# A change to a kernel

A Trainium2 kernel in raw Bass. Each change is traced through the code before it is run; then its result is given, and at the end why.

## The inputs

From the reference program:

~~~python
kernel_name = 'mk_xattn_ffn_d2_seqx_r4_cd0e2e'
~~~

The reference program's inputs, by name, type and shape:

~~~text
x: float32 [16, 256, 256]
itok_S_0_31: int32 [256]
ctx_1024: float32 [16, 256, 256]
mask_1x1xSxS2_fk1: float32 [1, 1, 256, 256]
L0_ffn_w_red: float32 [256, 16]
L0_ffn_wg: float32 [8, 16]
L0_ffn_W1: float32 [8, 256, 512]
L0_ffn_b1: float32 [8, 512]
L0_ffn_W2: float32 [8, 512, 256]
L0_ffn_b2: float32 [8, 256]
L1_xattn_Wq: float32 [256, 256]
L1_xattn_bq: float32 [256]
L1_xattn_Wk: float32 [256, 256]
L1_xattn_bk: float32 [256]
L1_xattn_Wv: float32 [256, 256]
L1_xattn_bv: float32 [256]
L1_xattn_Wo: float32 [256, 256]
L1_xattn_bo: float32 [256]
L1_ffn_gate_w: float32 [1024, 256]
L1_ffn_up_w: float32 [1024, 256]
L1_ffn_down_w: float32 [256, 1024]
L1_ffn_s_in: float32 [1]
L1_ffn_s_in_down: float32 [1]
~~~

## The kernel

This version passes the check below. Parts that the changes do not touch are left out, as marked.

~~~python
from contextlib import ExitStack
import numpy as np
import concourse.bass as bass
from concourse import mybir
ALU = mybir.AluOpType
ACT = mybir.ActivationFunctionType
AX = mybir.AxisListType
F32 = mybir.dt.float32
BF16 = mybir.dt.bfloat16
F16 = mybir.dt.float16
I32 = mybir.dt.int32
I16 = mybir.dt.int16
U32 = mybir.dt.uint32
P = 128
# ... lines 15 to 26 left out
class Steps:
    def __init__(self, eng, sem):
        self.eng, self.sem, self.n, self.i, self.per, self.start = eng, sem, 0, None, 0, 0
# ... lines 30 to 35 left out
    def put(self, ins):
        ins.then_inc(self.sem, 1)
        self.n += 1
        return self.n
    def need(self, n=None):
        n = self.n if n is None else n
        self.eng.wait_ge(self.sem, n if self.i is None else self.i * self.per + n)
# ... lines 43 to 57 stand in the diff
    JU = JS // 2
    PU = P // 2
    NCH = -(-((S + E1 * (JU - 1)) // JU) // 2)
# ... lines 61 to 66 left out
    NSL = -(-((NT + E2 * (P - 1)) // P) // 8) * 8
    NG2 = NSL // 4
    NSX = NSL + 8
# ... lines 70 to 72 left out
    HD = D // NH
    VW = HD + 1
    NC4 = NH // 4
    FF = gate_w.shape[1] * P
# ... lines 77 to 81 left out
    XB = NB + 1
    NTR = NG2 // 3
    assert NG2 == 3 * NTR + 1
# ... lines 85 to 87 left out
    with es:
        def sb(name, shape, dt=F32, stack=es):
            return stack.enter_context(nc.sbuf_tensor(name, shape, dt))
        def sem(name):
            return es.enter_context(nc.semaphore(name))
        def sem2(name):
            return [sem(f"{name}{h}") for h in range(2)]
        bank = [es.enter_context(nc.psum_tensor(f"bank{i}", [P, 512], F32)) for i in range(2)]
# ... lines 96 to 98 left out
        ident = sb("ident", [P, P])
        identb = sb("identb", [P, P], BF16)
        ones = sb("ones", [P, P])
        before = sb("before", [P, P])
# ... lines 103 to 107 left out
        jslot = sb("jslot", [P, JS, NB])
# ... lines 109 to 129 left out
        boundA = sb("boundA", [P, 10])
        boundc = sb("boundc", [P, 5])
        boundm = sb("boundm", [10, 1])
# ... lines 133 to 141 stand in the diff
        neg = sb("neg", [P, 2], F32, ea)
        ohs = sb("ohs", [P, 2, E1], F32, ea)
        chki = sb("chki", [E1, 1], I32, ea)
# ... lines 145 to 176 left out
        xt = xts[:, 0]
# ... lines 178 to 194 left out
        bt = sb("bt", [1, 4, NSX], F32, ea)
        b_row = sb("b_row", [1, NSX], I32, ea)
        b_exp = sb("b_exp", [1, NSX], I32, ea)
# ... lines 198 to 204 stand in the diff
        dl = sb("dl", [P, 4, E2], F32, ea)
        th = sb("th", [P, 4, E2], F32, ea)
        num = sb("num", [P, 4, E2], F32, ea)
# ... lines 208 to 292 left out
        s_const, s_itok, s_w, s_gatew, s_zero0 = sem("s_const"), sem("s_itok"), sem("s_w"), sem("s_gatew"), sem("s_zero0")
        s_v, s_p = sem("s_v"), sem("s_p")
        s_pe0, s_dv0, s_sq0 = sem("s_pe0"), sem("s_dv0"), sem("s_sq0")
        s_tab, s_ctn = sem("s_tab"), sem2("s_ctn")
        s_gath, s_scat = [[sem(f"{n}{k}") for k in range(m)] for n, m in (("s_gath", NXG), ("s_scat", 3))]
        s_st, s_sd = sem2("s_st"), sem2("s_sd")
        s_nmr, s_xn, s_t, s_xt = sem("s_nmr"), sem("s_xn"), sem("s_t"), sem("s_xt")
        s_cen, s_gw, s_gwc, s_get, s_gex, s_eci, s_wm, s_wp = [
            sem(n) for n in ("s_cen", "s_gw", "s_gwc", "s_get", "s_gex", "s_eci", "s_wm", "s_wp")]
        s_mm, s_x1, s_oh, s_rk, s_pos = sem("s_mm"), sem("s_x1"), sem("s_oh"), sem("s_rk"), sem("s_pos")
# ... lines 303 to 310 stand in the diff
        s_cw, s_kbz = sem("s_cw"), sem("s_kbz")
        s_cx = [sem(f"s_cx{k}") for k in range(3)]
        s_csd = sem("s_csd")
        s_cb, s_cxn, s_ct, s_cxt, s_ck, s_cke, s_cq, s_cqe, s_cv, s_cve = [
            sem(n) for n in ("s_cb", "s_cxn", "s_ct", "s_cxt", "s_ck", "s_cke", "s_cq", "s_cqe", "s_cv", "s_cve")]
        s_S, s_sub, s_exp, s_pT, s_pTe, s_pv, s_cn, s_cT, s_cTe, s_wo, s_fin = [
            sem(n) for n in ("s_S", "s_sub", "s_exp", "s_pT", "s_pTe", "s_pv", "s_cn", "s_cT", "s_cTe", "s_wo", "s_fin")]
        s_add = sem("s_add")
        s_cdone = sem("s_cdone")
        s_wr = sem("s_wr")
        s_ctx, s_bnd, s_bndT, s_flag, s_vg, s_vn = [sem(n) for n in ("s_ctx", "s_bnd", "s_bndT", "s_flag", "s_vg", "s_vn")]
        n_cb, n_xn, n_ct, n_xt, n_kv, n_kb, n_q, n_qe = [sem(n) for n in ("n_cb", "n_xn", "n_ct", "n_xt", "n_kv", "n_kb", "n_q", "n_qe")]
        n_kc, n_va, n_bo = s_cke, s_cve, s_wo
        n_S, n_add, n_fo, n_sub, n_exp, n_pT, n_pTe, n_pv = [sem(n) for n in ("n_S", "n_add", "n_fo", "n_sub", "n_exp", "n_pT", "n_pTe", "n_pv")]
        n_cn, n_cT, n_cTe, n_wo, n_fin = [sem(n) for n in ("n_cn", "n_cT", "n_cTe", "n_wo", "n_fin")]
        s_wl, s_wq, s_wT, s_wTe = [sem(n) for n in ("s_wl", "s_wq", "s_wT", "s_wTe")]
        s_dst, s_dsd, s_xq, s_xqT, s_xqe, s_gm, s_um, s_sil, s_hq, s_hT, s_hTe, s_dn, s_y = [
            sem(n) for n in ("s_dst", "s_dsd", "s_xq", "s_xqT", "s_xqe", "s_gm", "s_um", "s_sil", "s_hq", "s_hT", "s_hTe",
                             "s_dn", "s_y")]
        s_h, s_gs, s_nm2, s_x4 = sem("s_h"), sem("s_gs"), sem("s_nm2"), sem("s_x4")
        s_ax, s_ah = sem("s_ax"), sem("s_ah")
        s_out = sem2("s_out")
        N_CONST = 12
        def count1(g):
            return min(4, NCH - 4 * g)
        block = es.enter_context(nc.Block())
# ... lines 337 to 343 stand in the diff
            sp.dma_start(wgT_s[:], wgT).then_inc(s_gatew, 16)
            for b0 in range(0, NB, 4):
                sp.dma_start(ctxN[:, b0:b0 + 4], ctxO[:, b0:b0 + 4]).then_inc(s_ctn[b0 // 8], 16)
            for b0 in range(0, NB, 4):
                sp.dma_start(ctxs[:, b0:b0 + 4, :, 0:S], ctxT[:, b0:b0 + 4]).then_inc(s_ctx, 16)
            sp.wait_ge(s_const, N_CONST)
# ... lines 350 to 356 stand in the diff
            sp.dma_start(WvS[:], WvT).then_inc(s_cw, 16)
            sp.dma_start(WoS[:], WoT).then_inc(s_cw, 16)
            sp.dma_start(bqS[:], bq).then_inc(s_cw, 16)
            sp.dma_start(bkS[:], bk).then_inc(s_cw, 16)
            sp.dma_start(bvS[:], bv.partition_broadcast(P)).then_inc(s_cw, 16)
            sp.dma_start(boS[:], bo.partition_broadcast(P)).then_inc(s_cw, 16)
            sp.dma_start(bvcS[:], bvc).then_inc(s_cw, 16)
            sp.dma_start(maskS[:], mask).then_inc(s_cw, 16)
# ... lines 365 to 369 left out
            for e in range(0, E2, 2):
                r = sp.value_load(zi[0:1, e:e + 1], min_val=0, max_val=E2 * R2)
                sp.dma_start(rows_d[bass.ds(r, P), :], zeros[:, 0:ROWW]).then_inc(s_zd, 16)
# ... lines 373 to 378 stand in the diff
            for u in range(2):
                sp.dma_start(row[0][:, u, :], rows_d[bass.ds(first[u], P), :]).then_inc(s_ld[0], 16)
            def load_group(g, h):
# ... lines 382 to 397 stand in the diff
            sp.wait_ge(s_bdone, 3)
            for t, n, k in [(0, 2, 0), (2, 2, 1), (4, 4, 1)] + [(t, 4, 2) for t in range(8, NTILE, 4)]:
                if t == 2:
                    sp.wait_ge(s_cx[0], 16)
                sp.dma_start(X2[:, 1 + t:1 + t + n, :], x2_d[t * P:(t + n) * P, :].rearrange("(t p) d -> p t d", p=P)).then_inc(s_cx[k], 16)
            sp.dma_start(gmx[:, 6:7], s_in.partition_broadcast(P)).then_inc(s_wl, 16)
            sp.dma_start(gmx[:, 7:8], s_in_down.partition_broadcast(P)).then_inc(s_wl, 16)
# ... lines 405 to 412 left out
        def _(pool):
# ... lines 414 to 419 left out
            pool.iota(jslot[:], pattern=[[1, JS], [0, NB]], base=0, channel_multiplier=0,
# ... lines 421 to 424 left out
            st.link(pool.memset(ident[:], 0.0))
            pool.affine_select(out=ident[:], in_=ident[:], compare_op=ALU.not_equal, fill=1.0, base=0,
# ... lines 427 to 436 left out
            pool.tensor_copy(identb[:], ident[:])
# ... lines 438 to 443 left out
            pool.memset(hid[:], 0.0)
            pool.memset(xts[:], 0.0)
            pool.memset(ctxs[:, NB:XB], 0.0).then_inc(s_const, 1)
            def gather(g):
                pool.sem_inc(s_idle, 1)
                for u in range(count1(g)):
                    pool.indirect_dma_start(xg[g % NXG][:, u, :], None, x,
                                            bass.IndirectOffsetOnAxis(ap=idxu[:, 4 * g + u:4 * g + u + 1], axis=0)).then_inc(s_gath[g % NXG], 16)
            def scatter(g):
                pool.wait_ge(s_pos, g + 1)
                pool.sem_inc(s_idle, 1)
                for u in range(count1(g)):
                    pool.indirect_dma_start(rows_d, bass.IndirectOffsetOnAxis(ap=pi[:, g % 3, u:u + 1], axis=0),
# ... lines 457 to 468 left out
            def rows_biased(g, h):
                pool.wait_ge(s_xb, g * 4 + 4)
                pool.wait_ge(s_rsc, g + 1)
                for u in range(4):
                    ex = pool.value_load(b_exp[0:1, bass.ds(g * 4 + u, 1)], min_val=0, max_val=E2 - 1)
                    if u == 0:
                        pool.sem_inc(s_idle, 1)
                    ins = pool.tensor_tensor(oT[:, u, :], b2s[:, bass.ds(ex, 1), :].rearrange("p o s -> p (o s)"),
# ... lines 477 to 479 left out
                pool.sem_inc(s_idle, 1)
                pool.tensor_tensor(row[h][:, :, 0:D], oT, row[h][:, :, 0:D], ALU.add).then_inc(s_rb, 1)
            def rows_back(g, h, us=range(4)):
                for u in us:
                    pool.wait_ge(s_x2, g * 4 + (u + 1))
                    pool.sem_inc(s_idle, 1)
                    pool.indirect_dma_start(x2_d, bass.IndirectOffsetOnAxis(ap=niU[:, h, u:u + 1], axis=0),
                                            row[h][:, u, 0:XW], None, bounds_check=NT - 1,
                                            oob_is_err=False).then_inc(s_sc2[h], 16)
# ... lines 489 to 496 left out
            for h in range(3):
                pool.wait_ge(s_sc2[h], 64 * NTR + (0 if h else 64))
# ... lines 499 to 502 left out
            def weight_scaled(k, first=False):
                if not first:
                    pool.wait_ge(s_wp, k)
                pool.sem_inc(s_idle, 1)
# ... lines 507 to 518 left out
            with pool.If(narrow == 1):
                def context(b):
                    pool.tensor_copy(nCB[:], ctxs[:, bass.ds(b, 2), :, S - KW:S].rearrange("p b c s -> p c b s")).then_inc(n_cb, 1)
                def add_rows(b, q):
                    pool.wait_ge(n_fo, b * 2 + (q + 2))
                    pool.sem_inc(s_idle, 1)
# ... lines 525 to 535 left out
                for h in range(2):
# ... lines 537 to 539 left out
                    pool.sem_inc(s_kbz, 1)
# ... lines 541 to 551 left out
                for b in range(NB - 4, NB + 1):
                    batch(b)
            with pool.Else():
                pool.sem_inc(s_cv, 1)
                with pool.Fori(0, NB) as b:
                    pool.wait_ge(s_cv, b + 1)
                    pool.tensor_copy(cb[:], ctxs[:, bass.ds(b, 1), :, 0:S].rearrange("p o c s -> p (o c) s")).then_inc(s_cb, 1)
                pool.wait_ge(s_cv, NB + 1)
# ... lines 560 to 563 left out
        def _(act):
# ... lines 565 to 569 left out
            for c in range(DC):
                ins = act.copy(ctxs[:, 0:NB, c, S:S + E2], gwp[:, c, 0:E2].unsqueeze(1).broadcast_to([P, NB, E2]))
            ins.then_inc(s_gwc, 1)
            for b in range(2):
                act.wait_ge(s_pe0, b + 6)
                act.copy(gexT[:, b, :], bank[4 + b]).then_inc(s_get, 1)
            def evacuate(g):
                for p in range(count1(g) // 2):
                    act.wait_ge(s_t, g * 2 + (p + 1))
                    for z in range(2):
                        ins = act.copy(xz[g % 2][:, 2 * p:2 * p + 2, z, :, z * PU:(z + 1) * PU],
                                       bank[p][:].rearrange("p (u c t) -> p u c t", u=2, c=DC)[..., z * PU:(z + 1) * PU])
                    ins.then_inc(s_xt, 1)
            def deviations(g, k):
                act.wait_ge(s_st[k], g + 1)
                var = row[g % 3][:, :, C_MR + 1] if k else mv[:, g % 3, :, 1]
                act.activation(var, var, ACT.Sqrt, bias=epsc[:, 0:1]).then_inc(s_sd[k], 1)
            def normalised(g):
                act.wait_ge(s_nmr, g + 1)
                for u in range(count1(g)):
                    ins = act.activation(xn0[:, u, :], xg[g % NXG][:, u, :], ACT.Identity, bias=nmr[:, g % 2, u:u + 1],
# ... lines 591 to 606 left out
            for e in range(1, E2, 2):
                r = act.value_load(zi[0:1, e:e + 1], min_val=0, max_val=E2 * R2)
                act.dma_start(rows_d[bass.ds(r, P), :], zeros[:, 0:ROWW]).then_inc(s_zd, 16)
            act.activation(tscr[:], tscr[:], ACT.Gelu)
            act.wait_ge(s_zero0, 16)
            act.wait_ge(s_btab, 1)
            first = [act.value_load(b_row[0:1, u:u + 1], min_val=0, max_val=E2 * R2) for u in range(2, 4)]
# ... lines 614 to 619 left out
                act.wait_ge(s_dl, g + 1)
                act.activation(th[:], dl[:], ACT.Tanh, scale=0.5).then_inc(s_th, 1)
            def rows_out(g):
# ... lines 623 to 653 stand in the diff
                act.wait_ge(s_cx[part], (16, 32, 16 * (NTILE // 4 - 2))[part])
                r = row_parts[part]
                act.activation(sd2[:, r], X2[:, r, D + 1], ACT.Sqrt, bias=epsc[:, 0:1]).then_inc(s_csd, 1)
# ... lines 657 to 662 left out
            def weights_out(t):
                act.wait_ge(s_wT, t + 1)
                to = (gT[:, :, 0:512], gT[:, :, 512:1024], uT[:, :, 0:512], uT[:, :, 512:1024], dT[:, :, 0:P], dT[:, :, P:2 * P])[t]
                act.copy(to, bank[(1, 6)[t % 2]][:].bitcast(BF16).rearrange("p (c o) -> p c o", c=DC if t < 4 else FT)).then_inc(s_wTe, 1)
            def tile_norm(g, g0):
                for u in range(4):
                    t = g * 4 + (u + 1)
                    ins = act.activation(x4s[g0 % 2][:, u * D:(u + 1) * D], X2[:, bass.ds(t, 1), 0:D].rearrange("p o d -> p (o d)"), ACT.Identity,
                                         bias=nm2[:, bass.ds(t, 1)], scale=rs2[:, bass.ds(t, 1)])
# ... lines 672 to 674 left out
                act.copy(xb[g0 % 2], top(x4s[g0 % 2])).then_inc(s_ax, 1)
            def done_roots(part):
                act.wait_ge(s_dst, part + 1)
                r = done_parts[part]
                act.activation(sd2[:, r], mv2[:, r, 1], ACT.Sqrt, bias=epsc[:, 0:1]).then_inc(s_dsd, 1)
# ... lines 680 to 683 left out
            narrow = act.value_load(flag[0:1, 0:1], min_val=0, max_val=1)
            with act.If(narrow == 1):
                def rows_norm(bt):
                    act.wait_ge(n_ct, bt)
                    for q in range(2):
                        t = bt * 2 + (q + 1)
                        act.activation(xn3[:, q, :], X2[:, bass.ds(t, 1), 0:D].rearrange("p o d -> p (o d)"), ACT.Identity,
                                       bias=nm2[:, bass.ds(t, 1)], scale=rs2[:, bass.ds(t, 1)]).then_inc(n_xn, 1)
                def rows_out(bt):
                    act.wait_ge(n_ct, bt + 1)
                    act.copy(xt3[:].rearrange("p c s -> p (c s)"), bank[6][:]).then_inc(n_xt, 1)
                def queries_out(bt, h):
                    act.wait_ge(n_q, bt + 1)
                    for c in range(DC):
                        ins = act.activation(nQT[h][:, c, :], bank[6][:, c * S:(c + 1) * S], ACT.Identity,
                                             bias=bq4[:, c:c + 1], scale=HD ** -0.5)
                    ins.then_inc(n_qe, 1)
                def values_out(b, q):
                    act.wait_ge(n_cT, b * 2 + (q + 1))
                    act.copy(ctxoT[:].rearrange("p c q -> p (c q)"), bank[0][:, 0:DC * P]).then_inc(n_cTe, 1)
# ... lines 704 to 709 left out
                def probs_out(b, q):
                    act.wait_ge(n_pT, b * 2 + (q + 1))
                    act.copy(nPT[q][:], turned).then_inc(n_pTe, 1)
                def keys_out(p):
                    act.wait_ge(n_kv, p + 1)
                    act.wait_ge(n_kb, p * 2)
                    for c in range(DC):
                        ins = act.activation(nK[:, c], bank[1][:, c * 2 * KW:(c + 1) * 2 * KW].rearrange("p (b s) -> p b s", b=2),
                                             ACT.Identity, bias=bkS[:, c:c + 1])
                    ins.then_inc(n_kc, 1)
                def context_out(b, h, first=False):
# ... lines 721 to 723 left out
                    for t in range(2):
                        ins = act.copy(nVB[h][KW * t:KW * t + KW, :, VW * t:VW * t + HD], V4[:, :, t, :])
                    ins.then_inc(n_va, 1)
                def batch(b, h, first=False, k=None, p=None, rows=False, last=False, end=False):
# ... lines 728 to 732 left out
                    if last:
# ... lines 734 to 741 left out
                    if not last and not end:
                        queries_out(b + 1, 1 - h)
                        if b is not NB - 2:
# ... lines 745 to 803 left out
            with act.Else():
                rows_roots(1)
                rows_roots(2)
                with act.Fori(0, NB) as b:
                    act.wait_ge(s_ct, b + 1)
                    act.copy(xt3[:].rearrange("p c s -> p (c s)"), bank[0][:]).then_inc(s_cxt, 1)
# ... lines 810 to 813 left out
                    for j in range(2 * NC4):
# ... lines 815 to 820 left out
                        if j % NC4 == NC4 - 1:
                            act.wait_ge(s_cT, b * 2 + (j // NC4 + 1))
                            act.copy(ctxoT[:].rearrange("p c q -> p (c q)"), bank[0][:, 0:DC * P]).then_inc(s_cTe, 1)
                act.wait_ge(s_fin, 2 * NB)
# ... lines 825 to 835 left out
            def x_out(g):
                act.wait_ge(s_xqT, g + 1)
                act.copy(xqT[:].rearrange("p u c t -> p (u c t)"), bank[0][:].bitcast(BF16)).then_inc(s_xqe, 1)
# ... lines 839 to 847 left out
            def hidden_half(t, u):
                act.wait_ge(s_h, 2 * t + 2)
                act.copy(hb[:, u * FF:(u + 1) * FF], upper(u)).then_inc(s_ah, 1)
# ... lines 851 to 865 left out
            def hidden_out(g, u):
                act.wait_ge(s_hT, g * 4 + (u + 1))
                act.copy(hqT[:, u % 2].rearrange("p c t -> p (c t)"), bank[(6, 0, 6, 6)[u]][:].bitcast(BF16)).then_inc(s_hTe, 1)
            def group(i, i0, norm=True):
# ... lines 870 to 887 left out
                hidden_out(i, 3)
# ... lines 889 to 896 left out
            for u in range(4):
                hidden_out(NGR - 1, u)
        @block.tensor
        def _(pe):
# ... lines 901 to 914 left out
            pe.matmul(bank[2][:, E1:2 * E1], chkb[:], ident[0:E1, 0:E1], start=False, stop=True).then_inc(s_pe0, 1)
# ... lines 916 to 923 left out
            for b in range(2):
                pe.wait_ge(s_ctn[b], 32)
                for c in range(DC):
                    for j in range(4):
                        e = 8 * b + 2 * j
                        ins = pe.matmul(bank[4 + b][32 * j:32 * j + 32, :], gwp[:, c, :], ctxN[:, e:e + 2, c, :],
                                        start=c == 0, stop=c == DC - 1)
                ins.then_inc(s_pe0, 1)
            for b in range(2):
                pe.wait_ge(s_get, b + 1)
                for n in range(4):
                    ins = pe.transpose(bank[6 + b][:, n * P:(n + 1) * P], gexT[:, b, n * P:(n + 1) * P], ident[:])
# ... lines 936 to 938 left out
            pe.wait_ge(s_ctx, 16 * (NB // 4))
            pe.wait_ge(s_gwc, 1)
            pe.wait_ge(s_gex, 1)
            def turn(g):
                for p in range(count1(g) // 2):
                    pe.wait_ge(s_xn, g * 2 + (p + 1))
                    for u in range(2):
                        for c in range(DC):
                            ins = pe.transpose(bank[p][:, (u * DC + c) * P:(u * DC + c + 1) * P],
                                               xn0[:, 2 * p + u, c * P:(c + 1) * P], ident[:])
                    ins.then_inc(s_t, 1)
            def products(g, p):
                if g:
                    pe.wait_ge(s_x1, (g - 1) * 2 + (p + 1))
                for u in (2 * p, 2 * p + 1):
                    for z in range(2):
                        ex = pe.value_load(eci[0:1, (g * 4 + u) * 2 + z:(g * 4 + u) * 2 + z + 1], min_val=0, max_val=E1 - 1)
                        for c in range(DC):
                            ins = pe.matmul(quad[:, u, 0:CW], xz[g % 2][:, u, z, c, :],
                                            ctxs[:, bass.ds(ex, 1), c, :].rearrange("p o s -> p (o s)"),
# ... lines 959 to 970 left out
            for g in range(NG):
# ... lines 972 to 975 left out
                if count1(g) > 2:
                    products(g, 1)
# ... lines 978 to 984 stand in the diff
                    for u in range(2):
                        for c in range(DC):
# ... lines 987 to 1039 stand in the diff
            pe.transpose(bank[6][0:10, 0:P], bound[:], ident[:]).then_inc(s_bndT, 1)
            pe.wait_ge(s_bnd, 2)
            pe.transpose(bank[6][:, P:P + 10], boundm[:].broadcast_to([10, P]), ident[0:10, 0:10]).then_inc(s_bndT, 1)
            pe.wait_ge(s_flag, 1)
            narrow = pe.value_load(flag[0:1, 0:1], min_val=0, max_val=1)
# ... lines 1045 to 1056 left out
            with pe.If(narrow == 1):
                def rows_in(bt, first=False):
# ... lines 1059 to 1061 left out
                    for q in range(2):
                        for c in range(DC):
                            ins = pe.transpose(bank[6][:, c * S + q * P:c * S + (q + 1) * P], xn3[:, q, c * P:(c + 1) * P], ident[:])
# ... lines 1065 to 1099 left out
                def probs_in(b, q, last=False):
                    pe.wait_ge(n_exp, b * 2 + (q + 1))
                    pe.wait_ge(n_add, b * 2 + (q + 1 if last else q + 2))
                    for c in range(DC):
                        for k in range(4):
                            ins = pe.transpose(turned[:, k, c * P:(c + 1) * P],
                                               nS[q][:, 4 * k + 2 * c:4 * k + 2 * c + 2, :].rearrange("p h s -> p (h s)"), ident[:])
# ... lines 1107 to 1121 left out
                def project_turn(b, q):
                    pe.wait_ge(n_cn, b * 2 + (q + 1))
                    pe.wait_ge(n_fo, b * 2 + (q + 1))
                    for k in range(DC):
                        ins = pe.transpose(bank[0][:, k * P:(k + 1) * P], nC[q][:, k * P:(k + 1) * P], ident[:])
# ... lines 1127 to 1132 left out
                def batch(b, h, first=False, p=None, last=False, end=False):
# ... lines 1134 to 1142 left out
                    if last:
                        pe.wait_ge(n_va, NB)
# ... lines 1145 to 1187 left out
                pe.wait_ge(n_fin, 2 * NB)
            with pe.Else():
# ... lines 1190 to 1255 left out
                pe.wait_ge(s_fin, 2 * NB)
# ... lines 1257 to 1294 left out
            def down(i, u, turn=False):
                pe.wait_ge(s_hTe, i * 4 + (u + 1))
                if turn:
                    hidden_in(i, 3)
                if u == 0:
                    pe.wait_ge(s_y, i * 4)
                for c in range(FT):
                    ins = pe.matmul(bank[(1, 7)[u // 2]][:, (u % 2) * D:(u % 2 + 1) * D], hqT[:, u % 2, c, :], dT[:, c, :],
                                    start=c == 0, stop=c == FT - 1)
                ins.then_inc(s_dn, 1)
# ... lines 1305 to 1327 left out
        def _(v):
# ... lines 1329 to 1401 left out
            def stats1(g):
# ... lines 1403 to 1406 left out
                v.sem_inc(s_idle, 1)
# ... lines 1408 to 1420 left out
            def row_stats(g):
# ... lines 1422 to 1426 left out
                v.sem_inc(s_idle, 1)
# ... lines 1428 to 1433 left out
            def choice(g):
# ... lines 1435 to 1438 left out
                v.sem_inc(s_idle, 1)
# ... lines 1440 to 1442 left out
                v.sem_inc(s_idle, 1)
# ... lines 1444 to 1496 left out
            st.link(ts(b_exp[:], bt[:, 0], float(E2 - 1), None, ALU.min))
# ... lines 1498 to 1505 left out
                red(bound[:, 3 + n:4 + n], a, AX.X, ALU.max, apply_absolute_value=True)
            red(bound[:, 5:6], maskS[:], AX.XY, ALU.max, apply_absolute_value=True)
            red(mrow[:, 0, :], maskS[:, :, 0:S - KW], AX.X, ALU.max)
# ... lines 1509 to 1517 stand in the diff
                for u in range(4):
                    ts(xn0[:, u, :], R[:, u, 0:D], R[:, u, C_MR:C_MR + 1], R[:, u, C_MR + 1:C_MR + 2],
                       ALU.subtract, ALU.mult).then_inc(s_xb, 1)
            def next_scores(g, h):
# ... lines 1522 to 1532 left out
                v.sem_inc(s_idle, 1)
# ... lines 1534 to 1538 left out
            def weight_sizes(k, steps):
                n, m = 2 * FT * D // PARTS, D * FT // DC // BLOCK // PARTS
                red(sizes[:, 0:2 * NWB // 3][:, bass.ds(k * (n // BLOCK), n // BLOCK)].rearrange("p (t b) -> p t b", t=8 * FT // PARTS),
                    wraw[:].rearrange("p n d -> p (n d)")[:, 0:2 * FT * D][:, bass.ds(k * n, n)]
                    .rearrange("p (t k b) -> p t b k", t=8 * FT // PARTS, k=BLOCK), AX.X, ALU.max, apply_absolute_value=True)
                steps.put(red(sizes[:, spans[2]].rearrange("p (t b) -> p t b", t=DC)[:, :, bass.ds(k * m, m)],
# ... lines 1545 to 1575 stand in the diff
                if not last:
                    next_scores(g + 1, (h + 1) % 3)
                else:
                    weight_sizes(PARTS - 2, st)
                outs(1)
                if last:
                    weight_sizes(PARTS - 1, st)
                elif h:
                    v.wait_ge(s_wr, 16 * 3)
                    weight_sizes(i * 2 + (h - 1), st)
                else:
                    context_size(i, 4)
                outs(2)
                if last:
# ... lines 1590 to 1596 stand in the diff
            with v.Fori(0, NTR) as i:
                st.enter(i, 3 * (7 + 4) + 2)
                for h in range(3):
                    experts(i * 3 + h, h, i)
                st.leave(NTR)
            experts(NG2 - 1, 0, NTR, last=True)
            v.wait_ge(s_x2, 4 * NG2)
# ... lines 1604 to 1619 left out
            narrow = v.value_load(flag[0:1, 0:1], min_val=0, max_val=1)
            def done_stats(part):
                v.sem_inc(s_idle, 1)
# ... lines 1623 to 1649 left out
            def each_block(ap, t):
                ap = ap.rearrange("p (t b) -> p t b", t=t)
                return ap.unsqueeze(2).broadcast_to([P, t, BLOCK, ap.shape[2]])
# ... lines 1653 to 1679 left out
            def normed(out_, t):
                src = X2[:, bass.ds(t + 1, 1), 0:D].rearrange("p o d -> p (o d)")
                if len(out_.shape) == 3:
# ... lines 1683 to 1704 left out
            def activation_scales(steps):
# ... lines 1706 to 1715 left out
                v.sem_inc(s_gs, 1)
# ... lines 1717 to 1831 left out
            with v.Else():
# ... lines 1833 to 1875 left out
                v.wait_ge(s_fin, 2 * NB)
# ... lines 1877 to 1890 left out
            for k in range(2):
                v.sem_inc(s_out[k], 16)
# ... lines 1893 to 1957 left out
def kernel(x, itok_S_0_31, ctx_1024, mask_1x1xSxS2_fk1, L0_ffn_w_red, L0_ffn_wg, L0_ffn_W1, L0_ffn_b1, L0_ffn_W2,
# ... lines 1959 to 1962 left out
    c = np.ascontiguousarray
    A = np.asarray
    B, S, D = x.shape
    NH, HD = 16, D // 16
    FF = L1_ffn_gate_w.shape[0]
    feat = np.arange(D).reshape(4, -1, BLOCK).transpose(0, 2, 1).ravel()
    units = np.arange(FF).reshape(-1, BLOCK).T.ravel()
    x, ctx_1024, mask_1x1xSxS2_fk1 = A(x)[..., feat], A(ctx_1024)[:, feat][..., feat], A(mask_1x1xSxS2_fk1)[..., feat]
    L0_ffn_w_red, L0_ffn_W1, L0_ffn_W2, L0_ffn_b2 = (A(L0_ffn_w_red)[feat], A(L0_ffn_W1)[:, feat], A(L0_ffn_W2)[..., feat],
                                                     A(L0_ffn_b2)[..., feat])
    L1_xattn_Wq, L1_xattn_Wk, L1_xattn_Wv = A(L1_xattn_Wq)[:, feat], A(L1_xattn_Wk)[:, feat], A(L1_xattn_Wv)[:, feat]
    L1_xattn_Wo, L1_xattn_bo = A(L1_xattn_Wo)[feat], A(L1_xattn_bo)[feat]
    L1_ffn_gate_w, L1_ffn_up_w, L1_ffn_down_w = (A(L1_ffn_gate_w)[units][:, feat], A(L1_ffn_up_w)[units][:, feat],
                                                 A(L1_ffn_down_w)[feat][:, units])
    def part(a, axis):
        a = np.moveaxis(A(a), axis, 0)
        a = a.reshape(D // P if a.shape[0] == D else a.shape[0] // P, P, *a.shape[1:])
        return np.moveaxis(a, 1, 0)
    wv = np.zeros((NH, HD + 1, D), np.float32)
    wv[:, 0:HD] = A(L1_xattn_Wv).reshape(NH, HD, D)
    bv = np.ones((NH, HD + 1), np.float32)
    bv[:, 0:HD] = A(L1_xattn_bv).reshape(NH, HD)
    arrays = {
        "x": c(A(x).reshape(B * S, D)),
        "itok": c(A(itok_S_0_31).reshape(S // P, P).T),
        "ctxT": c(A(ctx_1024).transpose(2, 0, 1).reshape(D // P, P, B, S).transpose(1, 2, 0, 3)),
        "ctxO": c(A(ctx_1024).reshape(B, S // P, P, D).transpose(2, 0, 1, 3)),
# ... lines 1990 to 1997 stand in the diff
        "bq": c(A(L1_xattn_bq).reshape(D // P, P).T),
        "WkT": c(part(L1_xattn_Wk, 1)),
        "bk": c(A(L1_xattn_bk).reshape(D // P, P).T),
        "WvT": c(wv.reshape(-1, D).T.reshape(D // P, P, -1).transpose(1, 0, 2)),
        "bv": c(bv.reshape(-1)),
        "bvc": c(A(L1_xattn_bv).reshape(D // P, P).T),
        "WoT": c(A(L1_xattn_Wo).T.reshape(D // P, P, D).transpose(1, 0, 2)),
        "bo": c(A(L1_xattn_bo)),
        "gate_w": c(A(L1_ffn_gate_w).reshape(FF // P, P, D).transpose(1, 0, 2)),
        "up_w": c(A(L1_ffn_up_w).reshape(FF // P, P, D).transpose(1, 0, 2)),
        "down_w": c(A(L1_ffn_down_w).reshape(D // P, P, FF).transpose(1, 0, 2)),
        "s_in": c(A(L1_ffn_s_in)),
        "s_in_down": c(A(L1_ffn_s_in_down)),
    }
    nc = bacc.Bacc("TRN2", target_bir_lowering=False, num_devices=1)
    args = [nc.dram_tensor(f"in_{k}", a.shape, mybir.dt.from_np(a.dtype), kind="ExternalInput").ap()
            for k, a in arrays.items()]
    args.append(nc.dram_tensor("out", (B * S, D), F32, kind="ExternalOutput").ap())
    two_layers_kernel(nc, *args)
    r = run_bass_kernel_spmd(nc, [{f"in_{k}": a for k, a in arrays.items()}], core_ids=[0])
    out = np.empty((B * S, D), np.float32)
    out[:, feat] = r.results[0]["out"]
    return out.reshape(B, S, D)
~~~

## The check

Each version is built for the chip and then run in the instruction-level simulator with its race detector on. The run must end, and the outputs must be finite and agree with the reference within bounds. A version can fail by a data race, a semaphore race, a deadlock, NaN or inf, wrong values, a read of memory that it has not written, or a refusal by the build. The simulator fills memory that was never written with NaN and refuses most reads of bytes that still belong to an earlier tile.

## Change 1, to the kernel above

~~~diff
--- before.py
+++ after.py
@@ -43,15 +43,17 @@
     def link(self, ins):
         self.put(ins)
         self.need()
-def two_layers_kernel(nc, x, itok, ctxT, ctxO, mask, w_redT, wgT, W1, b1, W2, b2,
+def two_layers_kernel(nc, x, itok, ctxT, ctxO, mask, w_redT, wgT, W1, W2, b2,
                       WqT, bq, WkT, bk, WvT, bv, bvc, WoT, bo, gate_w, up_w, down_w, s_in, s_in_down, out):
     NT, D = x.shape
     NB, S = ctxT.shape[1], ctxT.shape[3]
     DC = D // P
     E1 = NB
-    E2 = W1.shape[1]
-    H2 = W1.shape[3]
+    E2 = W1.shape[0]
+    H2 = W2.shape[2] * P
     HC2 = H2 // P
+    RING = 6
+    W1N = D // P * H2 + HC2
     NTILE = NT // P
     GR = wgT.shape[0]
     JS = P // NB
@@ -133,9 +135,9 @@
         mrow = sb("mrow", [P, 3, 2])
         flag = sb("flag", [1, 1], I32)
         ea = ExitStack()
-        W1s = sb("W1s", [P, E2, DC, H2], F32, ea)
+        early = sb("early", [P, E2 * DC * H2], F32, ea)
         W2s = sb("W2s", [P, E2, HC2, D], F32, ea)
-        b1s = sb("b1s", [P, E2, H2], F32, ea)
+        sb("apart", [P, E2 * H2], F32, ea)
         b2s = sb("b2s", [P, E2, D], F32, ea)
         itoki = sb("itoki", [P, 2], I32, ea)
         itf = sb("itf", [P, 2], F32, ea)
@@ -198,7 +200,8 @@
         hid = sb("hid", [P, 4, H2], F32, ea)
         xz = [hid[:].rearrange("p u h -> p (u h)").rearrange("p (u z c t) -> p u z c t", u=4, z=2, c=DC),
               xts[:].rearrange("p k u c t -> p (k u c t)").rearrange("p (u z c t) -> p u z c t", u=4, z=2, c=DC)]
-        ctxN = W1s[:].rearrange("p e c h -> p (e c h)").rearrange("p (e c d) -> p e c d", e=NB, c=DC)
+        ctxN = early[:].rearrange("p (e c d) -> p e c d", e=NB, c=DC)
+        W1r = early[:, 0:RING * W1N].rearrange("p (k n) -> p k n", k=RING)
         hidT = sb("hidT", [P, 2, HC2, P], F32, ea)
         gexT = hidT[:].rearrange("p k c t -> p k (c t)")
         lmx = sb("lmx", [P, 4], F32, ea)
@@ -303,8 +306,8 @@
         s_ziv, s_zd, s_btab = sem("s_ziv"), sem("s_zd"), sem("s_btab")
         s_ld, s_sc2 = [[sem(f"{n}{k}") for k in range(3)] for n in ("s_ld", "s_sc2")]
         s_dl, s_th, s_xb, s_tb, s_xtb = sem("s_dl"), sem("s_th"), sem("s_xb"), sem("s_tb"), sem("s_xtb")
-        s_h1, s_hb, s_ge, s_ht, s_hte, s_o, s_ot, s_x2 = (sem("s_h1"), sem("s_hb"), sem("s_ge"), sem("s_ht"), sem("s_hte"),
-                                                          sem("s_o"), sem("s_ot"), sem("s_x2"))
+        s_h1, s_ge, s_o, s_ot, s_x2 = sem("s_h1"), sem("s_ge"), sem("s_o"), sem("s_ot"), sem("s_x2")
+        s_w1 = [sem(f"s_w1{k}") for k in range(RING)]
         s_bdone = sem("s_bdone")
         s_rsc, s_rb, s_rbt = sem("s_rsc"), sem("s_rb"), sem("s_rbt")
         s_idle = sem("s_idle")
@@ -337,7 +340,6 @@
         @block.sync
         def _(sp):
             def load_expert(e):
-                sp.dma_start(W1s[:, bass.ds(e, 1)], W1[:, bass.ds(e, 1)]).then_inc(s_w, 16)
                 sp.dma_start(W2s[:, bass.ds(e, 1)], W2[:, bass.ds(e, 1)]).then_inc(s_w, 16)
             sp.dma_start(itoki[:], itok).then_inc(s_itok, 16)
             sp.dma_start(wredT_s[:], w_redT).then_inc(s_gatew, 16)
@@ -350,7 +352,6 @@
             sp.dma_start(rows_d[E2 * R2:E2 * R2 + P, :], zeros[:, 0:ROWW]).then_inc(s_zero0, 16)
             for k in range(NXG):
                 sp.wait_ge(s_gath[k], 64)
-            sp.dma_start(b1s[:], b1.rearrange("e h -> (e h)").partition_broadcast(P).rearrange("p (e h) -> p e h", e=E2)).then_inc(s_w, 16)
             sp.dma_start(b2s[:], b2.rearrange("e h -> (e h)").partition_broadcast(P).rearrange("p (e h) -> p e h", e=E2)).then_inc(s_w, 16)
             sp.dma_start(WqS[:], WqT).then_inc(s_cw, 16)
             sp.dma_start(WkS[:], WkT).then_inc(s_cw, 16)
@@ -373,6 +374,11 @@
             sp.wait_ge(s_zero0, 16)
             sp.wait_ge(s_btab, 1)
             first = [sp.value_load(b_row[0:1, u:u + 1], min_val=0, max_val=E2 * R2) for u in range(2)]
+            def first_weights(n, k):
+                ex = sp.value_load(b_exp[0:1, bass.ds(n, 1)], min_val=0, max_val=E2 - 1)
+                sp.dma_start(W1r[:, k, :], W1[bass.ds(ex, 1)].rearrange("o p n -> p (o n)")).then_inc(s_w1[k], 16)
+            for n in range(2):
+                first_weights(n, n)
             for k in range(3):
                 sp.wait_ge(s_scat[k], 16 * sum(count1(g) for g in range(k, NG, 3)))
             sp.wait_ge(s_zd, 16 * E2)
@@ -382,16 +388,25 @@
                 for u in range(4):
                     r = sp.value_load(b_row[0:1, bass.ds(g * 4 + u, 1)], min_val=0, max_val=E2 * R2)
                     sp.dma_start(row[h][:, u, :], rows_d[bass.ds(r, P), :]).then_inc(s_ld[h], 16)
+            for n in range(2, RING):
+                first_weights(n, n)
             for h in range(1, 3):
                 load_group(h, h)
             for n, w in enumerate((gate_w, up_w, down_w)):
                 sp.dma_start(wraw[:, n, :], w.rearrange("p t d -> p (t d)")).then_inc(s_wr, 16)
             with sp.Fori(0, NTR - 1) as i:
                 for h in range(3):
+                    for m in range(4 * h, 4 * h + 4):
+                        sp.wait_ge(s_ge, i * 12 + (m + 1))
+                        first_weights(i * 12 + (m + RING), m % RING)
                     sp.wait_ge(s_sc2[h], i * 64 + 64)
                     load_group(i * 3 + (h + 3), h)
-            sp.wait_ge(s_sc2[0], 64 * NTR)
-            load_group(NG2 - 1, 0)
+            for n in range(12 * (NTR - 1) + RING, NSL):
+                sp.wait_ge(s_ge, n - RING + 1)
+                first_weights(n, n % RING)
+                if n == 12 * (NTR - 1) + RING + 3:
+                    sp.wait_ge(s_sc2[0], 64 * NTR)
+                    load_group(NG2 - 1, 0)
             for h in range(3):
                 sp.wait_ge(s_ld[h], 64 * NTR + (0 if h else 64))
                 sp.wait_ge(s_sc2[h], 64 * NTR + (0 if h else 64))
@@ -623,31 +638,27 @@
                 for p in range(2):
                     act.wait_ge(s_tb, g * 2 + (p + 1))
                     act.copy(xt[:, 2 * p:2 * p + 2].rearrange("p u c t -> p (u c t)"), bank[p][:]).then_inc(s_xtb, 1)
-            def experts(g, last=False):
-                def gelu(u):
-                    act.wait_ge(s_hb, g * 4 + (u + 1))
-                    act.activation(hid[:, u, :], hid[:, u, :], ACT.Gelu).then_inc(s_ge, 1)
-                def hidden_out(u):
-                    act.wait_ge(s_ht, g * 4 + (u + 1))
-                    act.copy(hidT[:, u % 2].rearrange("p c t -> p (c t)"), bank[4 + u % 2][:]).then_inc(s_hte, 1)
-                gelu(0)
-                gelu(1)
-                hidden_out(0)
-                hidden_out(1)
-                gelu(2)
+            def experts(g, h, last=False):
+                def gelu(u, k):
+                    act.wait_ge(s_h1, g * 4 + (u + 1))
+                    for c in range(HC2):
+                        ins = act.activation(hid[:, u, c * P:(c + 1) * P], bank[2 + u][:, c * P:(c + 1) * P], ACT.Gelu,
+                                             bias=W1r[:, k, DC * H2 + c:DC * H2 + c + 1])
+                    ins.then_inc(s_ge, 1)
+                gelu(0, (4 * h) % RING)
+                gelu(1, (4 * h + 1) % RING)
+                gelu(2, (4 * h + 2) % RING)
                 if not last:
                     scores(g + 1)
-                gelu(3)
-                hidden_out(2)
-                hidden_out(3)
+                gelu(3, (4 * h + 3) % RING)
                 if not last:
                     rows_out(g + 1)
             scores(0)
             rows_out(0)
             with act.Fori(0, NTR) as i:
                 for h in range(3):
-                    experts(i * 3 + h)
-            experts(NG2 - 1, last=True)
+                    experts(i * 3 + h, h)
+            experts(NG2 - 1, 0, last=True)
             act.wait_ge(s_x2, 4 * NG2)
             act.drain().then_inc(s_bdone, 1)
             def rows_roots(part):
@@ -978,7 +989,7 @@
                 if g:
                     ranks(g - 1)
             ranks(NG - 1)
-            pe.wait_ge(s_w, 16 * (2 * E2 + 2))
+            pe.wait_ge(s_w, 16 * (E2 + 1))
             def rows_in(g):
                 pe.wait_ge(s_xb, g * 4 + 4)
                 for p in range(2):
@@ -987,53 +998,40 @@
                             ins = pe.transpose(bank[p][:, (u * DC + c) * P:(u * DC + c + 1) * P],
                                                xn0[:, 2 * p + u, c * P:(c + 1) * P], ident[:])
                     ins.then_inc(s_tb, 1)
-            def experts(g, last=False):
-                def expert(u):
-                    return pe.value_load(b_exp[0:1, bass.ds(g * 4 + u, 1)], min_val=0, max_val=E2 - 1)
+            def experts(g, i, h, last=False):
                 def up(u):
-                    ex = expert(u)
+                    m = 4 * h + u
                     pe.wait_ge(s_xtb, g * 2 + (u // 2 + 1))
-                    if u >= 2:
-                        pe.wait_ge(s_hb, g * 4 + (u - 1))
-                    for c in range(DC):
-                        ins = pe.matmul(bank[2 + u % 2][:], xt[:, u, c, :],
-                                        W1s[:, bass.ds(ex, 1), c, :].rearrange("p o s -> p (o s)"),
-                                        start=c == 0, stop=c == DC - 1)
+                    pe.wait_ge(s_w1[m % RING], i * 32 + (m // RING * 16 + 16))
+                    for n in range(HC2):
+                        for c in range(DC):
+                            ins = pe.matmul(bank[2 + u][:, n * P:(n + 1) * P], W1r[:, m % RING, c * H2 + n * P:c * H2 + (n + 1) * P],
+                                            xt[:, u, c, :], start=c == 0, stop=c == DC - 1)
                     ins.then_inc(s_h1, 1)
-                def turn_hidden(u):
+                def down(u):
+                    ex = pe.value_load(b_exp[0:1, bass.ds(g * 4 + u, 1)], min_val=0, max_val=E2 - 1)
                     pe.wait_ge(s_ge, g * 4 + (u + 1))
+                    pe.wait_ge(s_ot, g * 4 + (u + 1))
                     for c in range(HC2):
-                        ins = pe.transpose(bank[4 + u % 2][:, c * P:(c + 1) * P], hid[:, u, c * P:(c + 1) * P], ident[:])
-                    ins.then_inc(s_ht, 1)
-                def down(u):
-                    ex = expert(u)
-                    pe.wait_ge(s_hte, g * 4 + (u + 1))
-                    if u >= 2:
-                        pe.wait_ge(s_ot, g * 4 + (u - 1))
-                    for c in range(HC2):
-                        ins = pe.matmul(bank[6 + u % 2][:, 0:D], hidT[:, u % 2, c, :],
+                        ins = pe.matmul(bank[6 + u % 2][:, 0:D], hid[:, u, c * P:(c + 1) * P],
                                         W2s[:, bass.ds(ex, 1), c, :].rearrange("p o s -> p (o s)"),
                                         start=c == 0, stop=c == HC2 - 1)
                     ins.then_inc(s_o, 1)
                 up(0)
                 up(1)
                 up(2)
-                turn_hidden(0)
-                turn_hidden(1)
                 up(3)
                 down(0)
-                down(1)
-                turn_hidden(2)
-                turn_hidden(3)
                 if not last:
                     rows_in(g + 1)
+                down(1)
                 down(2)
                 down(3)
             rows_in(0)
             with pe.Fori(0, NTR) as i:
                 for h in range(3):
-                    experts(i * 3 + h)
-            experts(NG2 - 1, last=True)
+                    experts(i * 3 + h, i, h)
+            experts(NG2 - 1, NTR, 0, last=True)
             pe.wait_ge(s_x2, 4 * NG2)
             pe.drain().then_inc(s_bdone, 1)
             pe.wait_ge(s_bnd, 1)
@@ -1509,9 +1507,11 @@
             st.link(red(mrow[:, 1, :], maskS[:, :, S - KW:S], AX.X, ALU.max))
             st.link(tt(mrow[:, 2, :], mrow[:, 0, :], mrow[:, 1, :], ALU.subtract))
             red(bound[:, 6:7], mrow[:, 2, :], AX.X, ALU.max)
-            v.wait_ge(s_w, 16 * (2 * E2 + 2))
-            def next_rows(g, h, idx):
+            v.wait_ge(s_w, 16 * (E2 + 1))
+            def next_rows(g, h, idx, first=False):
                 R = row[h]
+                if not first:
+                    v.wait_ge(s_tb, g * 2)
                 v.wait_ge(s_ld[h], idx * 64 + 64)
                 st.link(red(lmx[:], R[:, :, C_LG:C_LG + E2], AX.X, ALU.max))
                 tt(dl[:], R[:, :, C_LG:C_LG + E2], bc(lmx[:], E2), ALU.subtract).then_inc(s_dl, 1)
@@ -1545,31 +1545,20 @@
                               wraw[:, 2].rearrange("p (t k b) -> p t b k", t=DC, k=BLOCK)[:, :, bass.ds(k * m, m), :], AX.X, ALU.max,
                               apply_absolute_value=True))
             def experts(g, h, i, last=False):
-                def expert(u):
-                    return v.value_load(b_exp[0:1, bass.ds(g * 4 + u, 1)], min_val=0, max_val=E2 - 1)
-                def hidden(u):
-                    ex = expert(u)
-                    v.wait_ge(s_h1, g * 4 + (u + 1))
-                    tt(hid[:, u, :], bank[2 + u % 2][:], b1s[:, bass.ds(ex, 1), :].rearrange("p o s -> p (o s)"),
-                       ALU.add).then_inc(s_hb, 1)
                 def outs(u):
                     v.wait_ge(s_o, g * 4 + (u + 1))
                     if u == 0:
                         v.wait_ge(s_rb, g + 1)
                     v.scalar_tensor_tensor(row[h][:, u, 0:D], bank[6 + u % 2][:, 0:D], sco[:, 1 + h, u:u + 1], row[h][:, u, 0:D],
                                            ALU.mult, ALU.add).then_inc(s_ot, 1)
-                    v.wait_ge(s_ot, g * 4 + (u + 1))
+                    v.wait_ge(s_ot, g * 4 + (u + 3))
                     st.link(v.bn_stats(bst[:, 0, u, :], row[h][:, u, 0:D]))
                     v.sem_inc(s_idle, 1)
                     v.bn_aggr(row[h][:, u, D:XW], bst[:, 0, u, :]).then_inc(s_x2, 1)
-                hidden(0)
-                hidden(1)
-                hidden(2)
                 if not last:
                     next_rows(g + 1, (h + 1) % 3, i + (h + 1) // 3)
                 else:
                     context_size(2 * NTR, 2, 3)
-                hidden(3)
                 if last:
                     context_size(2 * NTR + 1, 2, 4)
                 outs(0)
@@ -1590,7 +1579,8 @@
                     for n in range(3):
                         red(bound[:, 7 + n:8 + n], sizes[:, spans[n]], AX.X, ALU.max)
                 outs(3)
-            next_rows(0, 0, 0)
+            v.sem_inc(s_ot, 2)
+            next_rows(0, 0, 0, first=True)
             next_scores(0, 0)
             v.wait_ge(s_zero0, 16)
             v.wait_ge(s_zd, 16 * E2)
@@ -1990,8 +1980,8 @@
         "mask": c(A(mask_1x1xSxS2_fk1).reshape(S // P, P, S).transpose(1, 0, 2)),
         "w_redT": c(A(L0_ffn_w_red).T),
         "wgT": c(A(L0_ffn_wg).T),
-        "W1": c(A(L0_ffn_W1).reshape(8, D // P, P, -1).transpose(2, 0, 1, 3)),
-        "b1": c(A(L0_ffn_b1)),
+        "W1": c(np.concatenate([A(L0_ffn_W1).reshape(8, D // P, P, -1).transpose(0, 2, 1, 3).reshape(8, P, -1),
+                                A(L0_ffn_b1).reshape(8, -1, P).transpose(0, 2, 1)], axis=2)),
         "W2": c(A(L0_ffn_W2).reshape(8, -1, P, D).transpose(2, 0, 1, 3)),
         "b2": c(A(L0_ffn_b2)),
         "WqT": c(part(L1_xattn_Wq, 1)),
~~~

### Trace

**Step 1. The hunks in order.**
- Signature: `b1` goes. `E2 = W1.shape[0]`, `H2 = W2.shape[2] * P`, `RING = 6`, `W1N = D // P * H2 + HC2`.
- SBUF: `W1s` becomes flat `early`. `b1s` becomes the unnamed `apart`. `ctxN` and the ring `W1r` view `early`.
- Semaphores: `s_hb`, `s_ht`, `s_hte` go and six `s_w1` arrive.
- SP: the W1 and b1 loads go. `first_weights(n, k)` loads one slot of the ring.
- ACT: Gelu reads banks 2 to 5 with its bias from the ring. `hidden_out` goes.
- PE: `s_w` count is `E2 + 1`. `up` makes the transposed hidden directly, `turn_hidden` goes, and `down` reads `hid`.
- DVE: `hidden` goes, `next_rows` waits on `s_tb`, and `s_ot` is offset by 2.
- Host: W1 and b1 are packed together.

**Step 2. Shapes.** A bank of 512 splits as `(u c t)` with u=2, so DC=2 and D=256. The old `up` filled a bank, so H2=512, HC2=4 and W1N=2*512+4=1028. `early` holds 8*2*512=8192 words. The ring takes 6*1028=6168 of them, so it fits, and `apart` keeps the old `b1s` size. On the host, W1 becomes (8,128,1024) in order (c h) and b1 becomes (8,128,4), joined as (8,128,1028). W2 is (P,8,4,256), so `W2.shape[2]*P` is 512. `W1[bass.ds(ex,1)]` rearranged is [128,1028], the slot's shape. The argument list and the dictionary both lose `b1`.

**Step 3. Is the new algebra right?** `up` has the W1 chunk (128 features by 128 units) stationary and `xt[:, u, c, :]` (features by tokens) moving. The result is units by tokens in columns n*P. The bias is then per partition, and `DC*H2 + c` holds unit c*128+p, which matches `reshape(8,-1,P).transpose(0,2,1)`. `down` contracts units with `hid[:, u, c*P:...]` stationary and gives tokens by D. The transposes are no longer needed.

Could `start=c == 0` for n=1 harm n=0 in the same bank? It clears bits over the bank, not data, by the Trainium skill's PSUM page. Group n=0 is already closed and each group finishes before the next starts, so all four survive.

**Step 4. Ring indices.** The first six loads are n=0..5. Trip i loads `i*12 + m + 6` into `m % 6` after `s_ge >= i*12+m+1`. Since 12 is a multiple of 6, the slots agree. At i=0, m=0, block 6 goes to slot 0 after Gelu 0. PE waits `i*32 + (m//6*16+16)`: block 6 needs 32 on slot 0, its second load; block 12 (i=1, m=0) needs 48, its third.

The tail starts at 12*(NTR-1)+6 and runs to NSL=12*NTR+4. The loop's last block is 12*(NTR-2)+11+6=12*(NTR-1)+5, so there is no gap. The last group waits for `NTR*32+16`, which is load number 2*NTR+1 of slots 0 to 3. ACT's slots (4h+u)%6 match. Two loads of one slot are never in flight together, because the Gelu follows the PE wait for the full count.

**Step 5. Can a slot be overwritten while it is read?** PE reads it before `s_h1`. ACT waits for `s_h1`, reads all four bias columns in FIFO order, and the last one raises `s_ge`. SP waits for that. ACT sees the DMA's bytes through `s_w1` to PE to `s_h1`.

**Step 6. First loads.** They overwrite `ctxN`, which PE reads for the gate product. SP has passed `s_btab`, raised after the block table that those gate results feed. Is `b_exp` written before `s_btab`? The increment is in left out lines near `st.link(ts(b_exp[:] ...`. The link waits for the write, which fits an increment after it, but the printed lines do not prove it. This stays open.

**Step 7. `s_ot` with its offset.** `v.sem_inc(s_ot, 2)` comes before every counted increment on the same engine. After `outs(u)` of group g the value is 4g+u+3, just what DVE waits for. `down(u)` waits for 4g+u+1, so block 4g+u-2 has been read, the previous tenant of bank 6+u%2. At g=0, u=0 and 1 need 1 and 2 and pass; u=2 needs 3, from `outs(0)`. Across groups, `down(0)` at g=1 needs 5, from block 2, which used bank 6.

**Step 8. Banks 2 to 5.** `up(0)` of g+1 follows `s_xtb >= 2(g+1)+1`, raised in ACT's `rows_out(g+1)` after `gelu(3)` of g. ACT is FIFO, so all reads of banks 2 to 5 are over. For the first group, `s_xb`, `s_tb` and `s_xtb` carry the earlier readers. Gelu on one bank runs beside PE on another.

**Step 9. `hid`, `xt`, `xn0`.** `gelu(0)` of g+1 waits for its `s_h1`. That matmul is behind `down(3)` of g, and matmuls complete in order, so `hid` is free. `xt` is rewritten after `gelu(3)`, which followed all four `up`. `xn0` lost the protection of DVE's `s_h1` wait. Its replacement is `v.wait_ge(s_tb, g * 2)` with argument g+1, meaning the transposes of group g are complete. Banks 0 and 1 are rewritten by `rows_in(g+1)` after PE has passed `s_xtb` 2g+2.

**Step 10. Deadlock.** For group g, DVE runs `next_rows(g+1)` first; it needs `rows_in(g)`, issued in PE's `experts(g-1)`, and the row load. ACT's `scores(g+1)` sits before `gelu(3)` and needs only that DVE work. PE's `rows_in(g+1)` sits after `down(0)`, needing `gelu(0)` only. `down(1)` follows and `outs(0)` needs only `down(0)`. No cycle.

SP at group g issues blocks up to 4g+9 before waiting for `s_sc2`, so group g+1 (up to 4g+7) has its weights. At the tail with NTR=3, blocks 30 to 33 go out, then SP waits for group 6 to be scattered and loads group 9. Group 7 needs only blocks 28 to 31. Group 8 needs 34 and 35, but group 6's scatter does not depend on it. Pool's loop is partly left out; with rows up to group 8 already loaded, the printed waits `s_xb` and `s_x2` stay reachable.

**Step 11. Counts and operands.** `s_w` gets eight W2 loads and one b2 load, 16*9, matching both printed waits. The Gelu takes PSUM input, SBUF output and a [128,1] fp32 bias, which are legal. Three semaphores more give roughly 153 plus any extra from `NXG`, below the 256 of the chip; what the builder reserves is not shown.

**Step 12. Forecast.** No printed line yields a fault. The riskiest new access is the DMA into `W1r` over a slot still in use, closed by `sp.wait_ge(s_ge, i * 12 + (m + 1))`. Next is the unseen order of `b_exp` and `s_btab`, which would be a race if reversed. A pass is expected.

Verdict before the run: it passes the check (chance of passing: 80 in 100).

### Result

The version passed the check. It also gave the right result on a Trainium2 chip.

## Why change 1 passed

A near version failed with a data race:

~~~text
PsumBankConflict: PSUM bank conflict (core 0): PE WRITE(bank6) and the earlier DVE READ(bank6) both use PSUM bank 6, partitions 0-31, and nothing orders them: the earlier instruction is DVE instruction #542 and engine PE is only synchronized with DVE instructions through #538.
[cut]
~~~

From that version to this one:

~~~diff
--- before.py
+++ after.py
@@ -1012,6 +1012,5 @@
                     ex = pe.value_load(b_exp[0:1, bass.ds(g * 4 + u, 1)], min_val=0, max_val=E2 - 1)
                     pe.wait_ge(s_ge, g * 4 + (u + 1))
-                    if u >= 2:
-                        pe.wait_ge(s_ot, g * 4 + (u - 1))
+                    pe.wait_ge(s_ot, g * 4 + (u + 1))
                     for c in range(HC2):
                         ins = pe.matmul(bank[6 + u % 2][:, 0:D], hid[:, u, c * P:(c + 1) * P],
@@ -1553,5 +1552,5 @@
                     v.scalar_tensor_tensor(row[h][:, u, 0:D], bank[6 + u % 2][:, 0:D], sco[:, 1 + h, u:u + 1], row[h][:, u, 0:D],
                                            ALU.mult, ALU.add).then_inc(s_ot, 1)
-                    v.wait_ge(s_ot, g * 4 + (u + 1))
+                    v.wait_ge(s_ot, g * 4 + (u + 3))
                     st.link(v.bn_stats(bst[:, 0, u, :], row[h][:, u, 0:D]))
                     v.sem_inc(s_idle, 1)
@@ -1581,4 +1580,5 @@
                         red(bound[:, 7 + n:8 + n], sizes[:, spans[n]], AX.X, ALU.max)
                 outs(3)
+            v.sem_inc(s_ot, 2)
             next_rows(0, 0, 0, first=True)
             next_scores(0, 0)
~~~

The change removes DVE's `hidden`. With it goes the chain `s_hb`, `s_ge`, `s_ht`, `s_hte` that tied `down(0)` of a group to DVE work issued after the previous group's `outs`. The new chain reaches back only to `next_rows`, which DVE issues before those `outs`.

The replacement is `pe.wait_ge(s_ot, g * 4 + (u + 1))` with `v.sem_inc(s_ot, 2)`. `outs(u)` leaves 4g+u+3, so each `down` waits for the block two earlier, the last reader of its bank. For example, `down(0)` of group 1 needs 5, given by block 2 of group 0.

The near version waited only `if u >= 2`. `down(0)` could therefore write bank 6 while `outs(2)` of the previous group had yet to read it, and in the last group, where no `rows_in` comes between, `down(1)` could write bank 7 before `outs(3)` of the previous group had read it. Its message names a PE write and an earlier DVE read of bank 6, #542, with PE ordered only through #538. The pair is likely `down(0)` against the previous group's `outs(2)`, since `down(3)` had waited only for `outs(1)`. The deciding rule, an ordering between engines per bank and quadrant, is in both the message and the Trainium skill's PSUM page.

The trace in hindsight. The forecast was right. Step 7 decided it, with correct numbers, and covers the near version's fault.

False words:
- Step 10, "`outs(0)` needs only `down(0)`": it also waits for `s_rb`, g+1, which Pool raises after its waits on `s_xb` and `s_rsc`.
- Step 10, "needing `gelu(0)` only": `down(0)` also waits for `s_ot` at 4g+1, and `rows_in` waits for `s_xb`. Neither omission closes a cycle.
- Step 11, "roughly 153 plus any extra from `NXG`": the printed lists give 149 plus `NXG`.

Step 6's doubt about `b_exp` and `s_btab` rested on left-out lines, as did Pool's loop in step 10 and the `s_w` loads in step 11. The pass settles them for the checker.

To carry over. When a change removes an engine's stage from a loop, recompute for each double-buffered PSUM bank which wait orders the next group's first write after the previous group's last read. Waits placed only on later members of a group do not cover its first two.
